# A change to a kernel

A Trainium2 kernel in raw Bass. Each change is traced through the code before it is run; then its result is given, and at the end why.

## The inputs

From the reference program:

~~~python
kernel_name = 'mk_macaron_d2_jaxref_r4_c2dba2'
~~~

The reference program's inputs, by name, type and shape:

~~~text
L0_attn_x: float32 [2, 2048, 256]
L0_attn_Wq: float32 [256, 256]
L0_attn_Wk: float32 [256, 256]
L0_attn_Wv: float32 [256, 256]
L0_attn_Wo: float32 [256, 256]
L0_attn_Wa: float32 [256, 16]
L0_attn_ba: float32 [16]
L0_attn_Wb: float32 [256, 16]
L0_attn_bb: float32 [16]
L0_attn_Wgd: float32 [256, 128]
L0_attn_Wgu: float32 [128, 256]
L0_attn_rms_w: float32 [16, 16]
L0_attn_qcw: float32 [256, 4]
L0_attn_qcb: float32 [256]
L0_attn_kcw: float32 [256, 4]
L0_attn_kcb: float32 [256]
L0_attn_vcw: float32 [256, 4]
L0_attn_vcb: float32 [256]
L0_ffn_gate_w: float32 [8, 256]
L0_ffn_gate_b: float32 [8]
L0_ffn_expert_w: float32 [8, 256, 256]
L0_ffn_expert_b: float32 [8, 256]
L1_attn_Wq: float32 [256, 256]
L1_attn_bq: float32 [256]
L1_attn_Wk: float32 [256, 256]
L1_attn_bk: float32 [256]
L1_attn_Wv: float32 [256, 256]
L1_attn_bv: float32 [256]
L1_attn_Wo: float32 [256, 256]
L1_attn_bo: float32 [256]
L1_attn_Whel: float32 [16, 64, 16]
L1_attn_bhel: float32 [16, 64]
L1_ffn_prototypes: float32 [32, 256]
L1_ffn_B: float32 [32, 16, 256]
L1_ffn_A: float32 [32, 256, 16]
L1_ffn_bias: float32 [32, 256]
L1_ffn_temp: float32 []
~~~

## The kernel

This version passes the check below. Parts that the changes do not touch are left out, as marked.

~~~python
import math
from contextlib import ExitStack
import concourse.bass as bass
# ... lines 4 to 9 stand in the diff
AX = mybir.AxisListType
P = 128
B = 2
T = 2048
N = B * T
D = 256
CT = D // P
BLK = 512
NBLK = N // BLK
X_PIECES = 4
LN_EPS = 1e-5
PRODUCTS = ((0, 0), (0, 1), (1, 0))
LOG_EXP_SET = "natural_log_exp_and_others"
class Scope:
    def __init__(self, nc, stage):
        self.nc, self.stage, self.stack, self.semaphores = nc, stage, ExitStack(), []
    def __enter__(self):
# ... lines 27 to 32 left out
    def sb(self, name, shape, dtype=F32):
        return self.stack.enter_context(self.nc.sbuf_tensor(f"{self.stage}_{name}", shape, dtype))
    def ps(self, name, shape, dtype=F32):
        return self.stack.enter_context(self.nc.psum_tensor(f"{self.stage}_{name}", shape, dtype))
    def sem(self, name):
        self.semaphores.append(self.nc.alloc_semaphore(f"{self.stage}_{name}"))
        return self.semaphores[-1]
def tokens(i, size=BLK):
    return bass.ds(i * size, size)
def over_tiles(ap, tiles):
    return ap.unsqueeze(1).broadcast_to([ap.shape[0], tiles, ap.shape[1]])
def load_constants(nc, c, dram):
    loaded = nc.alloc_semaphore("constants_loaded")
    c["x_loaded"] = [nc.alloc_semaphore(f"x_loaded{piece}") for piece in range(X_PIECES)]
    with nc.Block() as block:
        @block.sync
        def _(sp):
            for name in ("mean_matrix", "identity", "head_sum"):
                sp.dma_start(c[name][:], dram[name]).then_inc(loaded, 16)
            for piece in range(X_PIECES):
                at = tokens(piece, N // X_PIECES)
# ... lines 54 to 58 left out
def layer_norm(nc, c, stage, xn, sums, parts=None, x_loaded=None):
    x, mean_matrix = c["x"], c["mean_matrix"]
    SLOTS = 4
    with Scope(nc, stage) as s:
        mean = s.ps("mean", [P, 2, BLK])
        var = s.ps("var", [P, 2, BLK])
        centred = s.sb("centred", [P, SLOTS, CT, BLK])
        squares = s.sb("squares", [P, SLOTS, CT, BLK])
        log_var = s.sb("log_var", [P, 2, BLK])
        rstd = s.sb("rstd", [P, 2, BLK])
        mean_ready, centred_ready, squares_ready = s.sem("mean_ready"), s.sem("centred_ready"), s.sem("squares_ready")
        var_ready, log_ready, rstd_ready, normed = s.sem("var_ready"), s.sem("log_ready"), s.sem("rstd_ready"), s.sem("normed")
        high_ready = s.sem("high_ready")
        with nc.Block() as block:
            @block.tensor
            def _(pe):
                for n in range(NBLK + 2):
# ... lines 76 to 83 left out
                    if n >= 2:
                        m = n - 2
                        pe.wait_ge(squares_ready, m + 1)
                        if m >= 2:
                            pe.wait_ge(log_ready, m - 1)
                        for tile in range(CT):
                            mm = nc.tensor.matmul(var[:, m % 2], mean_matrix[:], squares[:, m % SLOTS, tile], start=tile == 0, stop=tile == CT - 1)
                        mm.then_inc(var_ready, 1)
            @block.scalar
            def _(act):
                nc.scalar.preload_act_table_set(LOG_EXP_SET)
                for n in range(NBLK + 4):
                    if n < NBLK:
# ... lines 97 to 99 left out
                        nc.scalar.activation(squares[:, n % SLOTS], centred[:, n % SLOTS], ACT.Square).then_inc(squares_ready, 1)
                    if 2 <= n < NBLK + 2:
                        m = n - 2
                        act.wait_ge(var_ready, m + 1)
                        nc.scalar.activation(log_var[:, m % 2], var[:, m % 2], ACT.Ln, bias=c["ln_eps"][:, 0:1]).then_inc(log_ready, 1)
                        act.wait_ge(log_ready, m + 1)
                        if m >= 2:
                            act.wait_ge(normed, (m - 1) * CT)
                        nc.scalar.activation(rstd[:, m % 2], log_var[:, m % 2], ACT.Exp, scale=-0.5).then_inc(rstd_ready, 1)
                    if n >= 4 and parts is not None:
                        m = n - 4
                        act.wait_ge(normed, (m + 1) * CT)
                        nc.scalar.activation(parts[:, 0, :, tokens(m)], xn[:, :, tokens(m)], ACT.Copy).then_inc(high_ready, 1)
            @block.vector
            def _(dve):
                for n in range(NBLK + 5 if parts is not None else NBLK + 3):
                    if n < NBLK:
# ... lines 117 to 119 left out
                        nc.vector.tensor_tensor(centred[:, n % SLOTS], x[:, :, tokens(n)], over_tiles(mean[:, n % 2], CT), ALU.subtract
# ... lines 121 to 141 left out
def gated_experts(nc, c, dram, stage, x_loaded=None):
    E = dram["gate_w"].shape[2]
    x = c["x"]
    with Scope(nc, stage) as s:
# ... lines 146 to 153 left out
        bias = expert[:, :, CT * D:]
# ... lines 155 to 160 left out
        chosen = s.sb("chosen", [P, B, E])
# ... lines 162 to 169 left out
        high_ready, rest_ready = s.sem("high_ready"), s.sem("rest_ready")
        pre_ready, hidden_ready, added = s.sem("pre_ready"), s.sem("hidden_ready"), s.sem("added")
        SLOTS = 4
        PER_EXPERT = NBLK * CT
        CREDIT = 2 * PER_EXPERT
        with nc.Block() as block:
# ... lines 176 to 207 left out
            def _(act):
                for b in range(B):
                    act.wait_ge(gate_step, 5)
                    nc.scalar.activation(powers[:, b], logits[:, b], ACT.Exp,
                                         bias=minus_max[:, b:b + 1]).then_inc(powers_ready, 1)
# ... lines 213 to 217 left out
                def gelus(pair, last):
                    for k in range(2 * PER_EXPERT):
# ... lines 220 to 223 left out
                        nc.scalar.activation(hidden[:, k % SLOTS], pre[:, k % SLOTS], ACT.Gelu,
                                             bias=bias[:, k // PER_EXPERT, k % CT:k % CT + 1]
# ... lines 226 to 279 left out
def prototype_mixture(nc, c, dram, stage, result=None):
    NP = dram["proto_rows"].shape[0]
    RANK = dram["proto_B"].shape[2] // NP
    RT = NP * RANK // P
    TILES = N // P
    PER_BLK = BLK // P
    x = c["x"]
    with Scope(nc, stage) as s:
# ... lines 288 to 299 left out
        bias = s.sb("bias", [NP, D])
        spread = s.sb("spread", [NP, NP * RANK])
        numbers = s.sb("numbers", [P, NP])
        squares = s.sb("squares", [P, 2, CT, BLK])
# ... lines 304 to 306 left out
        which = s.sb("which", [P, TILES, 8], U32)
# ... lines 308 to 321 left out
        turned = s.ps("turned", [P, 2, BLK])
# ... lines 323 to 325 left out
        loaded, table_step = s.sem("loaded"), s.sem("table_step")
        squares_ready, d2_ready, clamped_ready, dist_ready = s.sem("squares_ready"), s.sem("d2_ready"), s.sem("clamped_ready"), s.sem("dist_ready")
        turned_ready, route_step, ratio_ready, picked_ready = s.sem("turned_ready"), s.sem("route_step"), s.sem("ratio_ready"), s.sem("picked_ready")
        mix_turned_ready, mix_ready = s.sem("mix_turned_ready"), s.sem("mix_ready")
        stored = s.sem("stored")
# ... lines 331 to 335 left out
        CREDIT = 4
        with nc.Block() as block:
# ... lines 338 to 347 left out
            def turn_distances(pe, n):
                pe.wait_ge(dist_ready, n + 1)
                for k in range(PER_BLK):
                    tile = n * PER_BLK + k
                    half, at = divmod(tile * NP, BLK)
                    mm = nc.tensor.transpose(turned[:, half, at:at + NP], dist[:, tile * P:(tile + 1) * P], c["identity"][0:NP, 0:NP])
# ... lines 354 to 375 left out
                        mm = nc.tensor.transpose(mix_turned[0:NP, n % 2, k * P:(k + 1) * P], picked[:, 0, n * PER_BLK + k], c["identity"][:])
# ... lines 377 to 428 left out
            def _(act):
# ... lines 430 to 438 left out
                for table, parts in TABLES:
                    nc.scalar.activation(parts[:, 0], table[:], ACT.Copy).then_inc(tables_high, 1)
                nc.scalar.activation(spread_exact[:], spread[:], ACT.Copy).then_inc(tables_high, 1)
                act.wait_ge(route_step, 2 + 2 * TILES)
                nc.scalar.activation(ratio[:], gap[:], ACT.Exp).then_inc(ratio_ready, 1)
                for n in range(NBLK):
                    act.wait_ge(mix_turned_ready, n + 1)
                    nc.scalar.activation(mix_parts[:, 0, tokens(n)], mix_turned[0:NP, n % 2], ACT.Copy).then_inc(mix_high_ready, 1)
                act.sem_inc(wide_ready, AHEAD)
                with act.Fori(0, NBLK // 2) as pair:
                    for k in range(2 * RT):
# ... lines 450 to 452 left out
                        nc.scalar.activation(wide[:, k % 2], wide_sum[:, k % 2], ACT.Copy).then_inc(wide_ready, 1)
                        act.wait_ge(low_ready, count + 1 + AHEAD)
                        act.wait_ge(used, count + 1)
                        nc.scalar.activation(low_parts[:, 0, k % 4], low[:, k % 2], ACT.Copy).then_inc(low_high_ready, 1)
            @block.vector
            def _(dve):
# ... lines 459 to 470 left out
                for n in range(NBLK):
                    dve.wait_ge(d2_ready, n + 1)
                    nc.vector.tensor_scalar(dist[:, tokens(n)], d2[0:NP, n % 2], p2[:, 0:1], 0.0, ALU.add, ALU.max).then_inc(clamped_ready, 1)
                dve.wait_ge(turned_ready, NBLK)
                nc.vector.tensor_scalar(scores[:].rearrange("p t n -> p (t n)"), turned[:].rearrange("p a b -> p (a b)"),
# ... lines 476 to 482 left out
                nc.vector.tensor_tensor(gap[:], top[:, :, 1], top[:, :, 0], ALU.subtract).then_inc(route_step, 1)
                done = 2 + 2 * TILES
                dve.wait_ge(route_step, done)
                nc.vector.tensor_copy(whichf[:], which[:]).then_inc(route_step, 1)
                dve.wait_ge(ratio_ready, 1)
                nc.vector.tensor_scalar(share[:, 1], ratio[:], 1.0, None, ALU.add).then_inc(route_step, 1)
                dve.wait_ge(route_step, done + 2)
                nc.vector.reciprocal(share[:, 0], share[:, 1]).then_inc(route_step, 1)
                dve.wait_ge(route_step, done + 3)
                nc.vector.tensor_scalar(share[:, 0], share[:, 0], 0.5, None, ALU.mult).then_inc(route_step, 1)
                dve.wait_ge(route_step, done + 4)
                nc.vector.tensor_tensor(share[:, 1], share[:, 0], ratio[:], ALU.mult).then_inc(route_step, 1)
                for rank in range(2):
                    nc.vector.tensor_tensor(picked[:, rank], numbers[:].unsqueeze(1).broadcast_to([P, TILES, NP]),
                                            whichf[:, :, rank:rank + 1].broadcast_to([P, TILES, NP]), ALU.is_equal).then_inc(route_step, 1)
                dve.wait_ge(route_step, done + 7)
                for rank in range(2):
                    nc.vector.tensor_tensor(picked[:, rank], picked[:, rank],
                                            share[:, rank].unsqueeze(2).broadcast_to([P, TILES, NP]), ALU.mult).then_inc(route_step, 1)
                dve.wait_ge(route_step, done + 9)
                nc.vector.tensor_tensor(picked[:, 0], picked[:, 0], picked[:, 1], ALU.add).then_inc(picked_ready, 1)
                for n in range(NBLK):
                    dve.wait_ge(mix_high_ready, n + 1)
                    nc.vector.tensor_tensor(mix_parts[:, 1, tokens(n)], mix_turned[0:NP, n % 2], mix_parts[:, 0, tokens(n)], ALU.subtract
                                            ).then_inc(mix_ready, 1)
                dve.sem_inc(low_ready, AHEAD)
                dve.sem_inc(used, CREDIT)
                dve.sem_inc(added, CT)
                dve.sem_inc(low_rest_ready, AHEAD)
                with dve.Fori(0, NBLK // 2) as pair:
                    for k in range(2 * RT + 1):
# ... lines 514 to 518 left out
                        if k > 0 and k % RT == 0:
                            n = pair * 2 + k // RT - 1
                            dve.wait_ge(used, (n + 1) * RT + CREDIT)
                            for o in range(CT):
                                nc.vector.tensor_tensor(x[:, o, tokens(n)], x[:, o, tokens(n)], out[:, o], ALU.add).then_inc(added, 1)
HEADS = 16
HD = D // HEADS
HX = 64
PAIRS = HX // 2
BH = B * HEADS
QG = P // PAIRS
QT = T // P
LOGIT_SCALE = 1.0 / 64
DOT_SCALE = 8.0
MAX_ROW = HX + 3 * HD
V_SCALE = 16.0
PROB_SCALE = 256.0
ONES = 2 * HD
V_COLS = ONES + 1
def project_qkv(nc, c, dram, stage, xn, qk, v):
    with Scope(nc, stage) as s:
        w_qk = s.sb("w_qk", [P, 2, CT, D])
        w_v = s.sb("w_v", [P, CT, D])
        b_qk = s.sb("b_qk", [P, 2, CT])
        b_v = s.sb("b_v", [P, D])
        v_sum = s.sb("v_sum", [P, 2, D])
        high = s.sb("high", [P, 2, T], F16)
        rest = s.sb("rest", [P, 2, T], F16)
        acc = s.ps("acc", [P, 4, BLK])
        loaded, acc_ready, qk_ready, v_ready = s.sem("loaded"), s.sem("acc_ready"), s.sem("qk_ready"), s.sem("v_ready")
        high_ready, rest_ready, v_step = s.sem("high_ready"), s.sem("rest_ready"), s.sem("v_step")
        stored = [s.sem(f"stored{slot}") for slot in range(2)]
        steps = [(w, tile, n) for w in range(2) for tile in range(CT) for n in range(NBLK)]
        HALF = NBLK // B
        with nc.Block() as block:
            @block.sync
            def _(sp):
                for tile, table in ((w_qk, "att_w_qk"), (w_v, "att_w_v"), (b_qk, "att_b_qk"), (b_v, "att_b_v")):
                    sp.dma_start(tile[:], dram[table]).then_inc(loaded, 16)
                for r in range(len(steps) // HALF):
                    w, tile, n = steps[r * HALF]
                    rows = w * BH * HD + (n // HALF) * D + tile * P
                    sp.wait_ge(rest_ready, (r + 1) * HALF)
                    sp.dma_start(dram["att_dot"][0, rows:rows + P], high[:, r % 2]).then_inc(stored[r % 2], 16)
                    sp.dma_start(dram["att_dot"][1, rows:rows + P], rest[:, r % 2]).then_inc(stored[r % 2], 16)
                for slot in range(2):
                    sp.wait_ge(stored[slot], len(steps) // HALF * 16)
            @block.tensor
            def _(pe):
                pe.wait_ge(loaded, 64)
                for k, (w, tile, n) in enumerate(steps):
                    if k >= 4:
                        pe.wait_ge(qk_ready, k - 3)
                    for t in range(CT):
                        mm = nc.tensor.matmul(acc[:, k % 4], w_qk[:, w, t, tile * P:(tile + 1) * P], xn[:, t, tokens(n)],
                                              start=t == 0, stop=t == CT - 1)
                    mm.then_inc(acc_ready, 1)
                for i in range(N // P):
                    k = len(steps) + i
                    if i < 4:
                        pe.wait_ge(qk_ready, k - 3)
                    else:
                        pe.wait_ge(v_ready, i - 3)
                    for t in range(CT):
                        mm = nc.tensor.matmul(acc[:, k % 4, 0:D], xn[:, t, i * P:(i + 1) * P], w_v[:, t], start=t == 0, stop=t == CT - 1)
                    mm.then_inc(acc_ready, 1)
            @block.scalar
            def _(act):
                for k, (w, tile, n) in enumerate(steps):
                    act.wait_ge(acc_ready, k + 1)
                    nc.scalar.activation(qk[:, tile, w, tokens(n)], acc[:, k % 4], ACT.Identity,
                                         bias=b_qk[:, w, tile:tile + 1]).then_inc(qk_ready, 1)
            @block.vector
            def _(dve):
                for k, (w, tile, n) in enumerate(steps):
                    r, at = divmod(k, HALF)
                    scale = 1.0 if w else DOT_SCALE
                    dve.wait_ge(qk_ready, k + 1)
                    if r >= 2:
                        dve.wait_ge(stored[r % 2], r // 2 * 32)
                    nc.vector.tensor_scalar(high[:, r % 2, tokens(at)], qk[:, tile, w, tokens(n)], scale, None, ALU.mult).then_inc(high_ready, 1)
                    dve.wait_ge(high_ready, k + 1)
                    nc.vector.scalar_tensor_tensor(rest[:, r % 2, tokens(at)], qk[:, tile, w, tokens(n)], scale,
                                                   high[:, r % 2, tokens(at)], ALU.mult, ALU.subtract).then_inc(rest_ready, 1)
                for i in range(N // P):
                    k = len(steps) + i
                    dve.wait_ge(acc_ready, k + 1)
                    nc.vector.tensor_tensor(v_sum[:, i % 2], acc[:, k % 4, 0:D], b_v[:], ALU.add).then_inc(v_ready, 1)
                    by_head = v_sum[:, i % 2].rearrange("p (h d) -> p h d", h=HEADS)
                    columns = v[:, i // QT * HEADS:(i // QT + 1) * HEADS, i % QT]
                    dve.wait_ge(v_ready, i + 1)
                    nc.vector.tensor_scalar(columns[:, :, 0:HD], by_head, V_SCALE, None, ALU.mult).then_inc(v_step, 1)
                    dve.wait_ge(v_step, 2 * i + 1)
                    nc.vector.scalar_tensor_tensor(columns[:, :, HD:ONES], by_head, V_SCALE, columns[:, :, 0:HD],
# ... lines 613 to 745 stand in the diff
        WIDE = 64
        q = s.sb("q", [P, SLOTS, 2, T], F16)
        k = s.sb("k", [P, SLOTS, 2, T], F16)
        probs = s.sb("probs", [P, 4, T // 2])
        high = s.sb("high", [P, 4, T // 2], F16)
        rest = s.sb("rest", [P, 4, T // 2], F16)
        v_head = s.sb("v_head", [P, SLOTS, QT, WIDE], F16)
        maxima = s.sb("maxima", [P, QT * 4])
        tile_max = s.sb("tile_max", [P, QT])
        shift_row = s.sb("shift_row", [QT, P], F16)
        out_copy = s.sb("out_copy", [P, 2, BLK])
        scores = s.ps("scores", [P, 2, T // 2])
        peek = s.ps("peek", [P, 2, BLK])
        out = s.ps("out", [P, 2, BLK])
        ones_ready = s.sem("ones_ready")
        loaded = [s.sem(f"loaded{slot}") for slot in range(SLOTS)]
        shift_stored = [s.sem(f"shift_stored{slot}") for slot in range(SLOTS)]
        out_stored = [s.sem(f"out_stored{half}") for half in range(2)]
        v_ready, peek_ready, peek_read = s.sem("v_ready"), s.sem("peek_ready"), s.sem("peek_read")
        max_step, shift_turned, shift_row_ready = s.sem("max_step"), s.sem("shift_turned"), s.sem("shift_row_ready")
        scores_ready, probs_ready, high_ready = s.sem("scores_ready"), s.sem("probs_ready"), s.sem("high_ready")
        rest_a_ready, rest_b_ready, weighed, out_copied = s.sem("rest_a_ready"), s.sem("rest_b_ready"), s.sem("weighed"), s.sem("out_copied")
        STEPS = 2 * QT
# ... lines 769 to 777 left out
        W_CREDIT, H_CREDIT, R_CREDIT, K_CREDIT, O_CREDIT = 2 * STEPS, 4, 4, 2, 2
# ... lines 779 to 786 left out
        with nc.Block() as block:
            @block.sync
            def _(sp):
                hel, dot = dram["att_hel"], dram["att_dot"]
                def load(quad, slot):
                    head = quad * SLOTS + slot
                    at_q, at_k = bass.ds(head * PAIRS, PAIRS), bass.ds(head * PAIRS + BH * PAIRS, PAIRS)
                    for parity in range(2):
                        rows = slice(parity * PAIRS, (parity + 1) * PAIRS)
                        more_rows = slice(HX + parity * PAIRS, HX + (parity + 1) * PAIRS)
                        for tile, rows_of, number, source in (
                                (q, rows, 0, hel[0, parity, at_q]), (k, rows, 0, hel[0, parity, at_k]),
                                (q, rows, 1, hel[0, parity, at_q]), (k, rows, 1, hel[1, parity, at_k]),
                                (q, more_rows, 1, hel[1, parity, at_q]), (k, more_rows, 1, hel[0, parity, at_k])):
                            sp.dma_start(tile[rows_of, slot, number], source).then_inc(loaded[slot], 16)
                    for part, (q_part, k_part) in enumerate(((0, 0), (0, 1), (1, 0))):
                        rows = slice(HX + part * HD, HX + (part + 1) * HD)
                        sp.dma_start(q[rows, slot, 0], dot[q_part, bass.ds(head * HD, HD)]).then_inc(loaded[slot], 16)
                        sp.dma_start(k[rows, slot, 0], dot[k_part, bass.ds(head * HD + BH * HD, HD)]).then_inc(loaded[slot], 16)
# ... lines 806 to 809 left out
                def store_out(quad, slot, half):
                    head = quad * SLOTS + slot
                    sp.wait_ge(out_copied, head * 2 + half + 1 + O_CREDIT)
                    for j in (1, 0):
                        queries = tokens(half * 2 + j)
                        for part in range(2):
                            sp.dma_start(dram["att_o"][part, bass.ds(head * HD, HD), queries], out_copy[j * WIDE + part * HD:j * WIDE + (part + 1) * HD, half]
                                         ).then_inc(out_stored[half], 16)
                        sp.dma_start(dram["att_sum"][bass.ds(head, 1), queries], out_copy[j * WIDE + ONES:j * WIDE + V_COLS, half]).then_inc(out_stored[half], 16)
                def follow(quad, slot, last):
                    if exists(last, slot, 3):
                        sp.wait_ge(scores_ready, (quad * SLOTS + slot) * STEPS + 1)
# ... lines 822 to 830 left out
                with sp.Fori(0, QUADS - 1) as quad:
# ... lines 832 to 835 left out
                for half in range(2):
                    sp.wait_ge(out_stored[half], BH * 96 + 1)
            @block.gpsimd
            def _(pool):
                for slot in range(SLOTS):
                    nc.gpsimd.memset(v_head[:, slot, :, V_COLS:], 0.0)
                pool.sem_inc(rest_b_ready, R_CREDIT)
                with pool.Fori(0, QUADS) as quad:
                    for slot in range(SLOTS):
                        head = quad * SLOTS + slot
                        pool.wait_ge(weighed, (head + 1) * STEPS)
                        nc.gpsimd.tensor_copy(v_head[:, slot, :, 0:V_COLS], v[:, bass.ds(head, 1)].squeeze(1)).then_inc(v_ready, 1)
                        for step in range(STEPS):
                            pool.wait_ge(high_ready, head * STEPS + step + 1 + H_CREDIT)
                            pool.wait_ge(rest_a_ready, head * STEPS + step + R_CREDIT)
                            nc.gpsimd.tensor_tensor(rest[:, step % 4, SPLIT:], probs[:, step % 4, SPLIT:], high[:, step % 4, SPLIT:],
                                                    ALU.subtract).then_inc(rest_b_ready, 1)
            @block.tensor
            def _(pe):
# ... lines 855 to 866 left out
                    nc.tensor.transpose(out[0:QT, 0, 0:P], tile_max[:], c["identity"][:]).then_inc(shift_turned, 1)
                def score(quad, slot, step):
                    half, tile = divmod(step, QT)
# ... lines 870 to 878 left out
                def weigh(quad, slot, step):
                    half, tile = divmod(step, QT)
# ... lines 881 to 997 left out
def project_out(nc, c, dram, stage):
    x = c["x"]
    ROWS = P // BH
    with Scope(nc, stage) as s:
# ... lines 1002 to 1004 left out
        inv = s.sb("inv", [P, CT, N])
        parts = s.sb("parts", [P, 2, CT, N])
        acc = s.ps("acc", [P, 2, CT, BLK])
        sums_loaded, inverted, inv_stored, tables_loaded = s.sem("sums_loaded"), s.sem("inverted"), s.sem("inv_stored"), s.sem("tables_loaded")
        inv_loaded, loaded = ([s.sem(f"{name}{b}") for b in range(B)] for name in ("inv_loaded", "loaded"))
        whole, att_ready, acc_ready, added = s.sem("whole"), s.sem("att_ready"), s.sem("acc_ready"), s.sem("added")
        with nc.Block() as block:
# ... lines 1012 to 1044 left out
            def _(dve):
                def add(n):
# ... lines 1047 to 1065 left out
def helical_attention(nc, c, dram, stage):
    dram["att_dot"] = nc.dram_tensor("att_dot", (2, 2 * BH * HD, T), F16, kind="Internal").ap()
    dram["att_hel"] = nc.dram_tensor("att_hel", (2, 2, 2 * BH * PAIRS, T), F16, kind="Internal").ap()
# ... lines 1069 to 1071 left out
    with Scope(nc, stage) as s:
        v = s.sb("v", [P, BH, QT, V_COLS], F16)
        with Scope(nc, f"{stage}_prepare") as prepare:
            qk = prepare.sb("qk", [P, CT, 2, N])
# ... lines 1076 to 1087 left out
SPAN = 64
CHUNK = 8
CHUNKS = SPAN // CHUNK
# ... lines 1091 to 1094 left out
DECAY = Q_IN + CHUNK * HD
RECORD = DECAY + 1
def delta_gates(nc, c, dram, stage, xn):
    with Scope(nc, stage) as s:
# ... lines 1099 to 1105 left out
        acc = s.ps("acc", [P, 2, BLK])
        acc_down = s.ps("acc_down", [P, 2, BLK])
        acc_up = s.ps("acc_up", [P, 2, CT, BLK])
        loaded, ab_sum, ab_ready, ab_clipped = s.sem("loaded"), s.sem("ab_sum"), s.sem("ab_ready"), s.sem("ab_clipped")
        down_sum, down_ready, up_sum, gate_ready, stored = s.sem("down_sum"), s.sem("down_ready"), s.sem("up_sum"), s.sem("gate_ready"), s.sem("stored")
# ... lines 1111 to 1165 left out
def delta_projections(nc, c, dram, stage, xn, qkv):
    with Scope(nc, stage) as s:
# ... lines 1168 to 1170 left out
        acc = s.ps("acc", [P, 4, BLK])
        loaded, zeroed, acc_ready, pre_ready, first_tap_done, tap_done, silu_done = (
            s.sem("loaded"), s.sem("zeroed"), s.sem("acc_ready"), s.sem("pre_ready"), s.sem("first_tap_done"), s.sem("tap_done"), s.sem("silu_done"))
        rounds = [(w, tile) for w in range(3) for tile in range(CT)]
        PER_ROUND = (TAPS - 1) * B
        HALF = NBLK // B
        with nc.Block() as block:
# ... lines 1178 to 1194 left out
            def _(act):
                def silu(r):
                    w, tile = rounds[r]
                    for b in range(B):
                        act.wait_ge(tap_done, r * PER_ROUND + (TAPS - 2) * B + b + 1)
                        part = qkv[:, w, tile, b * T:(b + 1) * T]
                        nc.scalar.activation(part, part, ACT.Silu, bias=taps[:, w, tile, TAPS:TAPS + 1]).then_inc(silu_done, 1)
                act.wait_ge(zeroed, 1)
                for r in range(len(rounds)):
                    if r >= 2:
                        act.wait_ge(tap_done, (r - 1) * PER_ROUND)
                    for n in range(NBLK):
# ... lines 1207 to 1209 left out
                        if n % HALF == HALF - 1:
# ... lines 1211 to 1213 left out
                            nc.scalar.activation(qkv[:, w, tile, b * T:(b + 1) * T], pre[:, r % 2, b, 0:T], ACT.Copy,
                                                 scale=taps[:, w, tile, 0:1]).then_inc(first_tap_done, 1)
# ... lines 1216 to 1219 left out
            def _(dve):
                nc.vector.memset(pre[:, :, :, 0:TAPS - 1], 0.0).then_inc(zeroed, 1)
                for r, (w, tile) in enumerate(rounds):
                    for tap in range(1, TAPS):
                        for b in range(B):
                            part = qkv[:, w, tile, b * T:(b + 1) * T]
# ... lines 1226 to 1231 left out
def delta_normalise(nc, c, dram, stage, qkv):
    with Scope(nc, stage) as s:
        squares = s.sb("squares", [P, 2, BLK])
        log_sq = s.sb("log_sq", [P, 2, BLK])
        inv = s.sb("inv", [P, 2, BLK])
        sums = s.ps("sums", [P, 2, BLK])
        squares_ready, sums_ready, log_ready, inv_ready, unit_ready = (
            s.sem("squares_ready"), s.sem("sums_ready"), s.sem("log_ready"), s.sem("inv_ready"), s.sem("unit_ready"))
        negated, stored = s.sem("negated"), s.sem("stored")
        steps = [(w, tile, n) for w in range(2) for tile in range(CT) for n in range(NBLK)]
        with nc.Block() as block:
# ... lines 1243 to 1281 left out
            def _(dve):
                for tile in range(CT):
                    nc.vector.tensor_scalar(qkv[:, 2, tile], qkv[:, 2, tile], -1.0, None, ALU.mult).then_inc(negated, 1)
                for k, (w, tile, n) in enumerate(steps):
                    dve.wait_ge(inv_ready, k + 1)
                    part = qkv[:, w, tile, tokens(n)]
                    nc.vector.scalar_tensor_tensor(part, inv[:, k % 2], 1e6, part, ALU.min, ALU.mult).then_inc(unit_ready, 1)
def delta_chunks(nc, c, dram, stage, number):
    PARTS = P // BH
    RUNS = T // SPAN // PARTS // 2
    N_CHUNKS = RUNS * CHUNKS
    C = CHUNK
    with Scope(nc, stage) as s:
# ... lines 1295 to 1303 left out
        loaded, zeroed, terms_ready, terms_read, g_step = s.sem("loaded"), s.sem("zeroed"), s.sem("terms_ready"), s.sem("terms_read"), s.sem("g_step")
        own_ready, own_read = s.sem("own_ready"), s.sem("own_read")
        solve_step, copied, pool_done, dve_done = s.sem("solve_step"), s.sem("copied"), s.sem("pool_done"), s.sem("dve_done")
        stored = [s.sem(f"stored{slot}") for slot in range(2)]
        rows = [(run, w, t) for run in range(RUNS) for w in range(2) for t in range(C) if w == 1 or t >= 1]
# ... lines 1309 to 1313 left out
        SLOTS = 4
# ... lines 1315 to 1417 left out
def delta_recurrence(nc, c, dram, stage):
    C = CHUNK
    LANES = 2
    JL = JQ // LANES
    with Scope(nc, stage) as s:
# ... lines 1423 to 1435 left out
        loaded = [s.sem(f"loaded{slot}") for slot in range(2)]
        stored = [s.sem(f"stored{slot}") for slot in range(2)]
# ... lines 1438 to 1440 left out
        ROUNDS = T // SPAN
# ... lines 1442 to 1449 left out
        with nc.Block() as block:
            @block.sync
            def _(sp):
                def load(pair, slot):
                    for b in range(B):
                        half = slice(b * P // B, (b + 1) * P // B)
# ... lines 1456 to 1566 left out
        squares = s.sb("squares", [P, 2, CT, BLK])
        log_sq = s.sb("log_sq", [P, 2, CT, BLK])
        inv = s.sb("inv", [P, 2, CT, BLK])
        sums = s.ps("sums", [P, 2, CT, BLK])
        acc = s.ps("acc", [P, 2, CT, BLK])
        tables_loaded, loaded = s.sem("tables_loaded"), [s.sem(f"loaded{b}") for b in range(B)]
        eps_ready, squares_ready, sums_ready, log_ready, inv_ready, step_done, acc_ready, added = (
            s.sem("eps_ready"), s.sem("squares_ready"), s.sem("sums_ready"), s.sem("log_ready"), s.sem("inv_ready"),
            s.sem("step_done"), s.sem("acc_ready"), s.sem("added"))
# ... lines 1576 to 1645 left out
        dram[name] = nc.dram_tensor(name, (B, T // SPAN, D, SPAN), F32, kind="Internal").ap()
# ... lines 1647 to 1657 left out
    for part in range(2):
# ... lines 1659 to 1666 left out
            "identity": s.sb("identity", [P, P]),
# ... lines 1668 to 1731 left out
    arrays, dram = {}, {}
    for name, a in lay_out({k: np.asarray(v) for k, v in inputs.items()}).items():
        arrays[f"in_{name}"] = a
        dram[name] = nc.dram_tensor(f"in_{name}", a.shape, mybir.dt.from_np(a.dtype), kind="ExternalInput").ap()
# ... lines 1736 to 1739 left out
~~~

## The check

Each version is built for the chip and then run in the instruction-level simulator with its race detector on. The run must end, and the outputs must be finite and agree with the reference within bounds. A version can fail by a data race, a semaphore race, a deadlock, NaN or inf, wrong values, a read of memory that it has not written, or a refusal by the build. The simulator fills memory that was never written with NaN and refuses most reads of bytes that still belong to an earlier tile.

## Change 1, to the kernel above

~~~diff
--- before.py
+++ after.py
@@ -4,6 +4,7 @@
 from concourse import mybir
 F32 = mybir.dt.float32
 F16 = mybir.dt.float16
+BF16 = mybir.dt.bfloat16
 U32 = mybir.dt.uint32
 ALU = mybir.AluOpType
 ACT = mybir.ActivationFunctionType
@@ -613,133 +614,152 @@
                                                    ALU.mult, ALU.subtract).then_inc(v_step, 1)
                 nc.vector.memset(v[:, :, :, ONES], V_SCALE)
 def helical_features(nc, c, dram, stage, qk):
+    ACC = 3
+    COMBOS = CT * 2 * 2
+    PART_ROWS = (0, 32, 64)
+    K_ROWS = PART_ROWS[-1] + COMBOS
+    STEPS = T // BLK
+    ROUNDS = 2 * CT * 2
+    HALF = BLK // 2
+    blocks = [(group, w, b, n) for group in range(2 * CT) for w in range(2) for b in range(B) for n in range(STEPS)]
     with Scope(nc, stage) as s:
         w_hel = s.sb("w", [P, CT, 2, 2, P])
-        bias = s.sb("bias", [P, CT, 2, 2])
-        raw = s.sb("raw", [P, 2, 2, BLK])
-        squares = s.sb("squares", [P, 2, 2, BLK])
+        bias = s.sb("bias", [P, COMBOS])
+        bias_part = s.sb("bias_part", [K_ROWS, 2, P], BF16)
+        bias_left = s.sb("bias_left", [K_ROWS, 2, P])
+        bias_rows = s.sb("bias_rows", [K_ROWS, P], BF16)
+        chosen = s.sb("chosen", [K_ROWS, COMBOS, BLK], BF16)
+        squares = s.sb("squares", [P, 2, BLK])
         norm_sq = s.sb("norm_sq", [P, 2, BLK])
         log_sq = s.sb("log_sq", [P, 2, BLK])
         inv = s.sb("inv", [P, 2, BLK])
-        unit = s.sb("unit", [P, 2, 2, BLK])
+        unit = s.sb("unit", [P, 2, 2, 2, HALF])
         high = s.sb("high", [P, B, 2, 2, T // 2], F16)
         rest = s.sb("rest", [P, B, 2, 2, T // 2], F16)
-        acc = s.ps("acc", [P, 2, 2, BLK])
-        loaded, acc_ready, raw_ready, squares_ready = s.sem("loaded"), s.sem("acc_ready"), s.sem("raw_ready"), s.sem("squares_ready")
-        norm_ready, log_ready, inv_ready, unit_ready = s.sem("norm_ready"), s.sem("log_ready"), s.sem("inv_ready"), s.sem("unit_ready")
-        high_ready, rest_ready = s.sem("high_ready"), s.sem("rest_ready")
+        acc = s.ps("acc", [P, ACC, 2, BLK])
+        more_squares = s.ps("more_squares", [P, 2, BLK])
+        loaded, bias_loaded, bias_turned, bias_step, cleared, chosen_ready = (
+            s.sem("loaded"), s.sem("bias_loaded"), s.sem("bias_turned"), s.sem("bias_step"), s.sem("cleared"), s.sem("chosen_ready"))
+        acc_ready, squares_ready, norm_ready, log_ready = s.sem("acc_ready"), s.sem("squares_ready"), s.sem("norm_ready"), s.sem("log_ready")
+        inv_ready, unit_ready, high_ready, rest_ready = s.sem("inv_ready"), s.sem("unit_ready"), s.sem("high_ready"), s.sem("rest_ready")
         stored = [s.sem(f"stored{b}") for b in range(B)]
-        CREDIT = 2
-        STEPS = T // BLK
-        ROUNDS = 2 * CT * 2
-        def number(group, w, b, n):
-            return ((w + group * 2) * B + b) * STEPS + n
+        turned = more_squares[0:K_ROWS, 0, 0:P]
+        BIAS_STEPS = 10
+        def choose(row):
+            at = slice(row, row + COMBOS)
+            return chosen[at], c["identity"][at, at].unsqueeze(2).broadcast_to([COMBOS, COMBOS, BLK])
         with nc.Block() as block:
             @block.sync
             def _(sp):
+                sp.dma_start(bias[:], dram["att_hel_b"].rearrange("p t h c -> p (t h c)")).then_inc(bias_loaded, 16)
                 sp.dma_start(w_hel[:], dram["att_hel_w"]).then_inc(loaded, 16)
-                sp.dma_start(bias[:], dram["att_hel_b"]).then_inc(loaded, 16)
-                for group in range(2 * CT):
-                    with sp.Fori(0, 2) as w:
-                        for b in range(B):
-                            sp.wait_ge(rest_ready, number(group, w, b, STEPS) + CREDIT)
-                            rows = bass.ds((w * B + b) * (HEADS * PAIRS) + group * P, P)
-                            for parity in range(2):
-                                for part, tile in ((0, high), (1, rest)):
-                                    sp.dma_start(dram["att_hel"][part, parity, rows].rearrange("r (i u) -> r i u", i=2),
-                                                 tile[:, b, :, parity]).then_inc(stored[b], 16)
+                for k, (group, w, b, n) in enumerate(blocks):
+                    if n == STEPS - 1:
+                        sp.wait_ge(rest_ready, k + 1)
+                        rows = slice((w * B + b) * (HEADS * PAIRS) + group * P, (w * B + b) * (HEADS * PAIRS) + (group + 1) * P)
+                        for parity in range(2):
+                            for part, tile in ((0, high), (1, rest)):
+                                sp.dma_start(dram["att_hel"][part, parity, rows].rearrange("r (i u) -> r i u", i=2),
+                                             tile[:, b, :, parity]).then_inc(stored[b], 16)
                 for b in range(B):
-                    sp.wait_ge(stored[b], ROUNDS * 64 + 1)
+                    sp.wait_ge(stored[b], ROUNDS * 64)
             @block.tensor
             def _(pe):
-                pe.wait_ge(loaded, 32)
-                for group in range(2 * CT):
+                pe.wait_ge(bias_loaded, 16)
+                for row in PART_ROWS:
+                    nc.tensor.matmul(turned[row:row + COMBOS], bias[:], c["identity"][:], start=True, stop=True).then_inc(bias_turned, 1)
+                pe.wait_ge(loaded, 16)
+                pe.wait_ge(bias_step, BIAS_STEPS)
+                pe.wait_ge(chosen_ready, 3)
+                for k, (group, w, b, n) in enumerate(blocks):
                     tile, half = divmod(group, 2)
-                    with pe.Fori(0, 2) as w:
-                        for b in range(B):
-                            for n in range(STEPS):
-                                k = number(group, w, b, n)
-                                pe.wait_ge(raw_ready, k * 2 + 2)
-                                pe.wait_ge(squares_ready, k * 2 + 2)
-                                for comp in range(2):
-                                    mm = nc.tensor.matmul(acc[:, n % 2, comp], w_hel[:, tile, half, comp],
-                                                          qk[:, tile].rearrange("p w n -> p (w n)")[:, bass.ds(w * N + b * T + n * BLK, BLK)],
-                                                          start=True, stop=True)
-                                mm.then_inc(acc_ready, 1)
+                    if k >= ACC:
+                        pe.wait_ge(unit_ready, k - ACC + 1)
+                    for comp in range(2):
+                        nc.tensor.matmul(acc[:, k % ACC, comp], w_hel[:, tile, half, comp], qk[:, tile, w, tokens(b * STEPS + n)], start=True, stop=False)
+                        mm = nc.tensor.matmul(acc[:, k % ACC, comp], bias_rows[:], chosen[:, group * 2 + comp], start=False, stop=True)
+                    mm.then_inc(acc_ready, 1)
             @block.scalar
             def _(act):
+                def square(k):
+                    act.wait_ge(acc_ready, k + 1)
+                    if k >= 2:
+                        act.wait_ge(norm_ready, k - 1)
+                    else:
+                        act.wait_ge(bias_step, BIAS_STEPS)
+                    nc.scalar.activation(squares[:, k % 2], acc[:, k % ACC, 0], ACT.Square).then_inc(squares_ready, 1)
+                    nc.scalar.activation(more_squares[:, k % 2], acc[:, k % ACC, 1], ACT.Square).then_inc(squares_ready, 1)
+                def inverse_length(k):
+                    act.wait_ge(norm_ready, k + 1)
+                    nc.scalar.activation(log_sq[:, k % 2], norm_sq[:, k % 2], ACT.Ln).then_inc(log_ready, 1)
+                    act.wait_ge(log_ready, k + 1)
+                    if k >= 2:
+                        act.wait_ge(unit_ready, k - 1)
+                    nc.scalar.activation(inv[:, k % 2], log_sq[:, k % 2], ACT.Exp, scale=-0.5).then_inc(inv_ready, 1)
                 nc.scalar.preload_act_table_set(LOG_EXP_SET)
-                act.sem_inc(raw_ready, 2 * CREDIT)
-                act.sem_inc(squares_ready, 2 * CREDIT)
-                act.sem_inc(log_ready, CREDIT)
-                def squares_and_raw(group, w, b, n):
-                    tile, half = divmod(group, 2)
-                    k = number(group, w, b, n)
-                    act.wait_ge(acc_ready, k + 1)
-                    act.wait_ge(norm_ready, k + 1)
-                    for comp in range(2):
-                        nc.scalar.activation(squares[:, n % 2, comp], acc[:, n % 2, comp], ACT.Square,
-                                             bias=bias[:, tile, half, comp:comp + 1]).then_inc(squares_ready, 1)
-                    act.wait_ge(unit_ready, k + 1)
-                    for comp in range(2):
-                        nc.scalar.activation(raw[:, n % 2, comp], acc[:, n % 2, comp], ACT.Identity,
-                                             bias=bias[:, tile, half, comp:comp + 1]).then_inc(raw_ready, 1)
-                def inverse_length(group, w, b, n):
-                    k = number(group, w, b, n)
-                    act.wait_ge(norm_ready, k + 1 + CREDIT)
-                    nc.scalar.activation(log_sq[:, n % 2], norm_sq[:, n % 2], ACT.Ln).then_inc(log_ready, 1)
-                    act.wait_ge(log_ready, k + 1 + CREDIT)
-                    act.wait_ge(unit_ready, k + 1)
-                    nc.scalar.activation(inv[:, n % 2], log_sq[:, n % 2], ACT.Exp, scale=-0.5).then_inc(inv_ready, 1)
-                for group in range(2 * CT):
-                    with act.Fori(0, 2) as w:
-                        steps = [(b, n) for b in range(B) for n in range(STEPS)]
-                        for at in range(len(steps) + 1):
-                            if at < len(steps):
-                                squares_and_raw(group, w, *steps[at])
-                            if at >= 1:
-                                inverse_length(group, w, *steps[at - 1])
+                act.wait_ge(cleared, 1)
+                nc.scalar.activation(*choose(PART_ROWS[1]), ACT.Copy).then_inc(chosen_ready, 1)
+                for k in range(len(blocks) + 1):
+                    if k < len(blocks):
+                        square(k)
+                    if k >= 1:
+                        inverse_length(k - 1)
             @block.vector
             def _(dve):
-                dve.sem_inc(norm_ready, CREDIT)
-                dve.sem_inc(unit_ready, CREDIT)
-                for b in range(B):
-                    dve.sem_inc(stored[b], 1)
-                def square_sum(group, w, b, n):
-                    k = number(group, w, b, n)
-                    dve.wait_ge(squares_ready, k * 2 + 2 + 2 * CREDIT)
-                    dve.wait_ge(log_ready, k + 1)
-                    nc.vector.tensor_tensor(norm_sq[:, n % 2], squares[:, n % 2, 0], squares[:, n % 2, 1], ALU.add).then_inc(norm_ready, 1)
-                def unit_length(group, w, b, n):
-                    k = number(group, w, b, n)
-                    half_blk = slice(n * BLK // 2, (n + 1) * BLK // 2)
+                def split_bias():
+                    done = 0
+                    nc.vector.memset(chosen[:], 0.0).then_inc(cleared, 1)
+                    nc.vector.memset(bias_rows[:], 0.0).then_inc(bias_step, 1)
+                    done += 1
+                    dve.wait_ge(bias_turned, 3)
+                    for number, row in enumerate(PART_ROWS):
+                        at = slice(row, row + COMBOS)
+                        left = turned[at]
+                        for part in range(number):
+                            nc.vector.tensor_copy(bias_part[at, part], left).then_inc(bias_step, 1)
+                            done += 1
+                            dve.wait_ge(bias_step, done)
+                            nc.vector.tensor_tensor(bias_left[at, part], left, bias_part[at, part], ALU.subtract).then_inc(bias_step, 1)
+                            done += 1
+                            dve.wait_ge(bias_step, done)
+                            left = bias_left[at, part]
+                        nc.vector.tensor_copy(bias_rows[at], left).then_inc(bias_step, 1)
+                        done += 1
+                    assert done == BIAS_STEPS
+                    dve.wait_ge(cleared, 1)
+                    nc.vector.tensor_copy(*choose(PART_ROWS[0])).then_inc(chosen_ready, 1)
+                def square_sum(k):
+                    dve.wait_ge(squares_ready, k * 2 + 2)
+                    if k >= 2:
+                        dve.wait_ge(log_ready, k - 1)
+                    nc.vector.tensor_tensor(norm_sq[:, k % 2], more_squares[:, k % 2], squares[:, k % 2], ALU.add).then_inc(norm_ready, 1)
+                def unit_length(k):
                     dve.wait_ge(inv_ready, k + 1)
-                    dve.wait_ge(rest_ready, k + 1)
-                    nc.vector.scalar_tensor_tensor(unit[:, n % 2], over_tiles(inv[:, n % 2], 2), 1e12, raw[:, n % 2],
-                                                   ALU.min, ALU.mult).then_inc(unit_ready, 1)
-                    dve.wait_ge(unit_ready, k + 1 + CREDIT)
-                    if n == 0:
-                        dve.wait_ge(stored[b], (w + group * 2) * 64 + 1)
-                    nc.vector.tensor_copy(high[:, b, :, :, half_blk], unit[:, n % 2].rearrange("p i (u c) -> p i c u", c=2)).then_inc(high_ready, 1)
-                for group in range(2 * CT):
-                    with dve.Fori(0, 2) as w:
-                        steps = [(b, n) for b in range(B) for n in range(STEPS)]
-                        for at in range(len(steps) + 1):
-                            if at < len(steps):
-                                square_sum(group, w, *steps[at])
-                            if at >= 1:
-                                unit_length(group, w, *steps[at - 1])
+                    if k >= 2:
+                        dve.wait_ge(rest_ready, k - 1)
+                    nc.vector.scalar_tensor_tensor(unit[:, k % 2].rearrange("p i c u -> p i u c"), over_tiles(inv[:, k % 2], 2).rearrange("p i (u c) -> p i u c", c=2),
+                                                   1e12, acc[:, k % ACC].rearrange("p i (u c) -> p i u c", c=2), ALU.min, ALU.mult).then_inc(unit_ready, 1)
+                def round_units(k):
+                    group, w, b, n = blocks[k]
+                    dve.wait_ge(unit_ready, k + 1)
+                    if n == 0 and group * 2 + w >= 1:
+                        dve.wait_ge(stored[b], (group * 2 + w) * 64)
+                    nc.vector.tensor_copy(high[:, b, :, :, n * HALF:(n + 1) * HALF], unit[:, k % 2]).then_inc(high_ready, 1)
+                split_bias()
+                for k in range(len(blocks) + 1):
+                    if k < len(blocks):
+                        square_sum(k)
+                    if k >= 1:
+                        unit_length(k - 1)
+                        round_units(k - 1)
             @block.gpsimd
             def _(pool):
-                pool.sem_inc(rest_ready, CREDIT)
-                for group in range(2 * CT):
-                    with pool.Fori(0, 2) as w:
-                        for b in range(B):
-                            for n in range(STEPS):
-                                half_blk = slice(n * BLK // 2, (n + 1) * BLK // 2)
-                                pool.wait_ge(high_ready, number(group, w, b, n) + 1)
-                                nc.gpsimd.tensor_tensor(rest[:, b, :, :, half_blk], unit[:, n % 2].rearrange("p i (u c) -> p i c u", c=2),
-                                                        high[:, b, :, :, half_blk], ALU.subtract).then_inc(rest_ready, 1)
+                pool.wait_ge(cleared, 1)
+                nc.gpsimd.tensor_copy(*choose(PART_ROWS[2])).then_inc(chosen_ready, 1)
+                for k, (group, w, b, n) in enumerate(blocks):
+                    pool.wait_ge(high_ready, k + 1)
+                    nc.gpsimd.tensor_tensor(rest[:, b, :, :, n * HALF:(n + 1) * HALF], unit[:, k % 2], high[:, b, :, :, n * HALF:(n + 1) * HALF],
+                                            ALU.subtract).then_inc(rest_ready, 1)
 def head_attention(nc, c, dram, stage, v):
     with Scope(nc, stage) as s:
         SLOTS = 4
~~~

### Trace

1. The diff by hunk.
   - Header: adds `BF16`.
   - Constants: `ACC = 3`, `COMBOS = 8`, `PART_ROWS = (0, 32, 64)`, `K_ROWS = 72`, `STEPS = 4`, `ROUNDS = 8`, `HALF = 256`, and `blocks` with 4·2·2·4 = 64 entries.
   - SBUF: drops `raw` and halves `squares`. Adds `bias_part`, `bias_left`, `bias_rows` and `chosen`, and `unit` becomes [P, 2, 2, 2, 256].
   - PSUM: `acc` [P, 3, 2, 512] and `more_squares` [P, 2, 512]. `turned` aliases bank 0 of the latter.
   - Semaphores: drops `raw_ready` and all credits. Adds `bias_loaded`, `bias_turned`, `bias_step`, `cleared` and `chosen_ready`.
   - Sync: unrolled stores. Tensor: bias transposes and a bias matmul. Scalar: squares into SBUF and PSUM, plus one third of `chosen`. Vector: bias split, sums, unit straight from `acc`. GpSimd: one third of `chosen`, then `rest`.

2. Space. `acc` takes 3·2 = 6 banks and `more_squares` 2, so 8 of 8. The printed outer scopes hold only `sb` tensors (`v`, `qk`). Each `acc[:, slot, comp]` is 512 fp32, one bank. SBUF bytes of this scope before: 4096 + 32 + 8192 + 8192 + 12288 + 8192 + 32768 = 73760. After: 4096 + 32 + 512 + 1024 + 256 + 8192 + 4096 + 12288 + 8192 + 32768 = 71456. The stage shrinks.

3. Bias transposes. `nc.tensor.matmul(turned[row:row + COMBOS], bias[:], c["identity"][:], start=True, stop=True)` has K = 128, M = 8, N = 128 and outputs at partitions 0, 32 and 64. Does one `start=True` spoil another? The Trainium skill's PSUM page says the clear covers the bank times the written quadrants, and these are three quadrants. Nothing accumulates here either. Output starts of 0/32/64 are legal column tiles. `bias` is covered by `pe.wait_ge(bias_loaded, 16)`; `identity` comes from the constants block.

4. `split_bias` count. The memset gives 1. Row 0: copy to `bias_rows`, 2. Row 32: 3, 4, 5. Row 64: 6, 7, 8, 9, 10. This equals `BIAS_STEPS = 10`. Each part copy is waited on before its subtraction, and each subtraction before `left` is read. Only `turned[at]` is read, so the unwritten partitions 8..31 and 40..63 are not touched. `turned` is one PSUM input and `bias_part` is in SBUF on the same quadrant. For part 1, both inputs start at partition 64.

5. `bias_rows` is cleared whole, then rows 0..7 are copied with only `dve.wait_ge(bias_turned, 3)` between. Is that write after write a race? Both are Vector instructions on a strict FIFO queue, and the next one starts behind the previous one's pipe flush. The warning about that flush concerns reads of fresh data, and no byte is read here. The later rows wait on `bias_step` values that include the memset. A small risk stays with how the detector treats such a pair.

6. `chosen`. The memset posts `cleared`; Vector, Scalar and GpSimd each wait for 1, then write rows 0, 32 and 64. `identity[at, at]` starts on the same partition as its output, so row i, column j is 1 only for i = j. GpSimd touches SBUF only. PE waits `chosen_ready` ≥ 3, the sum of all three single increments, so no subset meets it. The other 48 rows are zero in both operands, not NaN.

7. Bias matmul. The product of `bias_rows` [72, 128] and `chosen[:, group * 2 + comp]` [72, 512] adds the three bf16 parts of one bias. The DRAM order (t h c) gives index 4t + 2h + c, and `group * 2 + comp` with group = 2·tile + half is the same. Three bf16 parts hold about 24 bits. The first matmul clears and writes all 128 partitions and 512 columns; the second has `start=False` and adds in fp32. Operands are bf16 with bf16.

8. Slots, first trips. PE runs k = 0, 1, 2 freely; k = 3 waits `unit_ready` ≥ 1. Scalar at k = 0 and 1 waits `bias_step` ≥ 10, so `turned` has been read before `more_squares[:, 0]` is overwritten. At k = 2 it waits `norm_ready` ≥ 1, the sum of block 0. Vector runs sum 0, sum 1, unit 0, round 0, sum 2, unit 1.

9. Middle trip, k = 30. PE reuses `acc` slot 0 after `unit_ready` ≥ 28, which is unit 27. Unit 27 follows inv 27, log 27, sum 27 and both squares 27, so both readers are done. Scalar writes `more_squares` bank 0 after `norm_ready` ≥ 29, i.e. sum 28. Vector may be reading bank 1 meanwhile. Scalar reads `acc` slot 0 while Vector may read slot 1 for unit 28, on other banks. No two engines share a bank.

10. Single-buffer pairs. `norm_sq[0]` at k = 30 waits `log_ready` ≥ 29, Ln of 28. `inv[0]` waits `unit_ready` ≥ 29. `unit[0]` waits `rest_ready` ≥ 29, so GpSimd has finished block 28. `log_sq[0]` is rewritten by Ln 30 after Exp 28: square 31 ran before it on `acc_ready` ≥ 32, which needs `unit_ready` ≥ 29, hence inv 28.

11. Deadlock? Inverse k−1 follows square k, which needs PE block k, which needs unit k−3. Vector reaches unit k−3 in trip k−2, needing from Scalar only squares through k−2 and inverse k−3. Every edge points backwards. Last trip: index 64 does only inverse 63, unit 63 and round 63.

12. Unit operands. The output is `unit` viewed p i u c, with steps 512, 1 and 256. `acc` and the broadcast `inv` take the same [P, 2, 256, 2] shape. One input is in PSUM. Is a three-free-dimension pattern legal for `scalar_tensor_tensor`? The Trainium skill states three 3-D patterns for the tensor_tensor layout; it does not say how many this one takes. The printed uses have at most two free dimensions. This is an open build risk, not a finding.

13. Layout. The old copy mapped unit "p i (u c)" to "p i c u"; the new `unit` is already [i, c, u], so `high` and `rest` get the same values. `n * HALF` runs 0, 256, 512, 768 in 1024.

14. Stores. Round r of batch b puts four DMAs of 16 on `stored[b]`. Vector waits `(group * 2 + w) * 64` before its n = 0 write, and the next round's DMAs need later `rest_ready` values, so only full counts meet the wait. GpSimd writes `rest` behind `high_ready`. Sync waits `rest_ready` ≥ k + 1, which implies `high` too. The end wait is 8·64 = 512. Row starts reach (1·2 + 1)·512 + 384 = 1920, plus 128 = 2048, the tensor's height.

15. Weighing. No certain fault stands. The riskiest new access is Scalar's write of `more_squares` over `turned`; `act.wait_ge(bias_step, BIAS_STEPS)` closes it. What remains is the pattern rank in step 12, then the unwaited overwrite in step 5. The forecast is a pass.

Verdict before the run: it passes the check (chance of passing: 74 in 100).

### Result

The version was refused by the build.

~~~text
AssertionError: scalar_tensor_tensor: out lowers to [[2048, 128], [512, 2], [1, 256], [256, 2]], which has 3 free dimensions of more than one element; the compiler back end takes at most two besides the partition dimension (contiguous dimensions merge: slice or rearrange the operand so that they do, or issue one scalar_tensor_tensor per outer index) (the compiler back end: "ScalarTensorTensor instruction requires 2D or 3D inputs")
  line 1100, in helical_attention: helical_features(nc, c, dram, f"{stage}_hel", qk)
  line 707, in helical_features: @block.vector
  line 753, in _: unit_length(k - 1)
  line 740, in unit_length: nc.vector.scalar_tensor_tensor(unit[:, k % 2].rearrange("p i c u -> p i u c"), over_tiles(inv[:, k % 2], 2).rearrange("p i (u c) -> p i u c", c=2),
~~~

## Trying a fix

Step 12 names the fault. In the message, [2048, 128] is the partition dimension, and [512, 2], [1, 256], [256, 2] are `i`, `u`, `c`: three free dimensions where two fit. One `scalar_tensor_tensor` per `i` leaves two, so every `unit_ready` count must double at all three of its printed waits.

~~~diff
--- before.py
+++ after.py
@@ -675,5 +675,5 @@
                     tile, half = divmod(group, 2)
                     if k >= ACC:
-                        pe.wait_ge(unit_ready, k - ACC + 1)
+                        pe.wait_ge(unit_ready, (k - ACC + 1) * 2)
                     for comp in range(2):
                         nc.tensor.matmul(acc[:, k % ACC, comp], w_hel[:, tile, half, comp], qk[:, tile, w, tokens(b * STEPS + n)], start=True, stop=False)
@@ -695,5 +695,5 @@
                     act.wait_ge(log_ready, k + 1)
                     if k >= 2:
-                        act.wait_ge(unit_ready, k - 1)
+                        act.wait_ge(unit_ready, (k - 1) * 2)
                     nc.scalar.activation(inv[:, k % 2], log_sq[:, k % 2], ACT.Exp, scale=-0.5).then_inc(inv_ready, 1)
                 nc.scalar.preload_act_table_set(LOG_EXP_SET)
@@ -738,9 +738,10 @@
                     if k >= 2:
                         dve.wait_ge(rest_ready, k - 1)
-                    nc.vector.scalar_tensor_tensor(unit[:, k % 2].rearrange("p i c u -> p i u c"), over_tiles(inv[:, k % 2], 2).rearrange("p i (u c) -> p i u c", c=2),
-                                                   1e12, acc[:, k % ACC].rearrange("p i (u c) -> p i u c", c=2), ALU.min, ALU.mult).then_inc(unit_ready, 1)
+                    for i in range(2):
+                        nc.vector.scalar_tensor_tensor(unit[:, k % 2, i].rearrange("p c u -> p u c"), inv[:, k % 2].rearrange("p (u c) -> p u c", c=2),
+                                                       1e12, acc[:, k % ACC, i].rearrange("p (u c) -> p u c", c=2), ALU.min, ALU.mult).then_inc(unit_ready, 1)
                 def round_units(k):
                     group, w, b, n = blocks[k]
-                    dve.wait_ge(unit_ready, k + 1)
+                    dve.wait_ge(unit_ready, (k + 1) * 2)
                     if n == 0 and group * 2 + w >= 1:
                         dve.wait_ge(stored[b], (group * 2 + w) * 64)
~~~

Each output now lowers to two free dimensions, 256 by 2, and both inputs merge to one. Two increments per block keep each wait behind both halves, and 64 blocks end at 128. Space is unchanged, and no dependency edge is added. The new risk is a missed count; all three waits are scaled. The build stopped before any simulation, so a hidden fault, such as the unwaited overwrite of step 5, could still show. Chance of passing: 80 in 100.

The patched version failed with a data race.

~~~text
RaceCondition: Single-core race (core 0)
WRITE(att_hel_bias_rows) without proper synchronization with prior op WRITE(att_hel_bias_rows) which is DVE instruction #4441, but this WRITE is only synchronized with DVE instructions through #4439.
Prior Instruction I-9645 : DVE Memset out=[dt.uint32@att_hel_bias_rows_set:[[64, 72], [1, 64]]] mode=Const constant=0  update:S[att_hel_bias_step]++1
Current Instruction I-9647 : DVE TensorCopy wait:S[att_hel_bias_turned]>=3 out=[dt.bfloat16@att_hel_bias_rows_set:[[128, 8], [1, 128]]] in=[dt.float32@att_hel_more_squares_set:[[1024, 8], [1, 128]]]  update:S[att_hel_bias_step]++1
~~~

### A second try, on top of the first

The first fault is gone: the version now builds, and a race that the refusal hid shows. The current copy, I-9647, writes `bias_rows[at]` for row 0 over bytes of the memset, I-9645, which is DVE instruction #4441; the copy is synchronized with DVE only through #4439. In `split_bias`, the memset posts the first `bias_step`, but only `dve.wait_ge(bias_turned, 3)` stands before that copy, and this counts Tensor increments. Step 5 took the queue order for enough. Rows 32 and 64 wait for counts of at least 3 that include the memset; the first `chosen` copy waits for `cleared`. A wait for `bias_step` at `done`, then 1, supplies the missing edge before the loop.

~~~diff
--- before.py
+++ after.py
@@ -712,4 +712,5 @@
                     nc.vector.memset(bias_rows[:], 0.0).then_inc(bias_step, 1)
                     done += 1
+                    dve.wait_ge(bias_step, done)
                     dve.wait_ge(bias_turned, 3)
                     for number, row in enumerate(PART_ROWS):
~~~

At the new line `done` is 1 and the memset is the only earlier increment of `bias_step`, so the wait counts exactly that write and cannot block. The counts still end at `BIAS_STEPS = 10`, and no space changes. Elsewhere the rewrites of `squares`, `norm_sq`, `inv`, `unit` and `acc` follow waits on their last readers. A later race or a value fault may still hide behind this early stop, which is the remaining risk. Chance of passing: 83 in 100.

The patched version passed the check.

The pass confirms that two instructions per block, with all three printed `unit_ready` waits doubled, build and give right values, and that the added `bias_step` wait ends the reported race; the patched version was not run on a chip. The patch cures both faults. It gives up the single `unit` instruction per block and the overlap of the `bias_rows` memset with the copy behind it. The direct read of `acc` and the new `unit` layout stay.

## Why change 1 failed

The limit on free dimensions comes from the build's message for `scalar_tensor_tensor`. Before the change this instruction wrote `unit` in natural order, and `tensor_copy` and the Pool subtraction did the parity split.

The matmuls of one accumulation group on one row tile need none, because TensorE's PSUM writes land in issue order. The Trainium skill's VectorE page lets an instruction that is not held start before the earlier one finishes. The old kernel had no `bias_rows`.

On a chip. The build refuses this version, so no program exists and nothing reaches a chip.

The trace in hindsight. Step 12 listed the output steps "512, 1 and 256", asked whether the pattern was legal, and closed with "an open build risk, not a finding"; step 15 still held, falsely, that "No certain fault stands" and forecast a pass. It treated the three operands as alike and never merged dimensions. Merging leaves three for `unit` but one for `acc` and two for `inv`, so only the output exceeds two. Every printed `scalar_tensor_tensor` in the old code has at most two free dimensions. That sign warranted more weight on a refusal, though it did not prove one. The 3-D layout that the step cited is no such sign: it belongs to `tensor_tensor`, and the old Pool `tensor_tensor` passed with `unit` at steps 512, 1 and 2.

Step 5 rested on a false premise, that the next Vector instruction always starts behind the flush. The memset of `bias_rows` and the copy over its first rows both start in quadrant 0, and no completion wait stood between them. The step left "a small risk" with the detector; once the build went through, the detector reported that very pair. That no byte is read does not help, since two writes also need an order. The patched version passes with that wait in place.

To carry over. When a permuting view moves onto `scalar_tensor_tensor`, lower each operand to steps and counts, merge contiguous dimensions, and check that at most two free ones remain.
